# A change to a kernel

A Trainium2 kernel in raw Bass. Each change is traced through the code before it is run; then its result is given, and at the end why.

## The inputs

From the reference program:

~~~python
kernel_name = 'mk_seq_postln_d4_jaxref_r8_6eb67b'
~~~

The reference program's inputs, by name, type and shape:

~~~text
L0_attn_x: float32 [16, 256, 128]
L0_attn_Wq: float32 [128, 128]
L0_attn_bq: float32 [128]
L0_attn_Wk: float32 [128, 128]
L0_attn_bk: float32 [128]
L0_attn_Wv: float32 [128, 128]
L0_attn_bv: float32 [128]
L0_attn_Wo: float32 [128, 128]
L0_attn_bo: float32 [128]
L0_ffn_router_w: float32 [128, 8]
L0_ffn_w1: float32 [8, 128, 512]
L0_ffn_b1: float32 [8, 512]
L0_ffn_w2: float32 [8, 512, 128]
L0_ffn_b2: float32 [8, 128]
L1_attn_W: float32 [384, 128]
L1_attn_b: float32 [384]
L1_ffn_W_r: float32 [128, 128]
L1_ffn_W_k: float32 [128, 128]
L1_ffn_W_v: float32 [128, 128]
L1_ffn_mu_r: float32 [128]
L1_ffn_mu_k: float32 [128]
L2_attn_Wq: float32 [128, 128]
L2_attn_Wk: float32 [128, 128]
L2_attn_Wv: float32 [128, 128]
L2_attn_Wo: float32 [128, 128]
L2_ffn_W_r: float32 [128, 128]
L2_ffn_W_k: float32 [128, 128]
L2_ffn_W_v: float32 [128, 128]
L2_ffn_mu_r: float32 [128]
L2_ffn_mu_k: float32 [128]
L3_attn_W_q: float32 [128, 64]
L3_attn_W_k: float32 [128, 64]
L3_attn_W_v: float32 [128, 64]
L3_attn_W_o: float32 [64, 128]
L3_ffn_gate_w: float32 [16, 128]
L3_ffn_w1: float32 [16, 128, 512]
L3_ffn_w2: float32 [16, 512, 128]
~~~

## The kernel

This version passes the check below. Parts that the changes do not touch are left out, as marked.

~~~python
from contextlib import ExitStack
import numpy as np
import concourse.bass as bass
from concourse import mybir
P = 128
D = 128
SEQS = 16
S = 256
TILES = SEQS * S // P
HEADS = 16
DH = D // HEADS
SLOTS = 4
# ... lines 13 to 31 left out
MATS = ["q0", "k0", "v0", "o0", "q1", "k1", "v1", "r1", "m1", "w1", "q2", "k2", "v2", "o2",
        "r2", "m2", "w2"]
COLS = ["bq0", "bk0", "bq1", "bk1", "mr1", "mk1", "mr2", "mk2"]
ROWS = ["bv0", "bo0", "bv1"]
class Seq:
    def __init__(self, n, slot, least, turn):
        self.n, self.slot, self.least, self.turn = n, slot, least, turn
    def back(self, k):
        return self.n - (k if isinstance(self.n, int) else min(k, self.least))
def sweep(eng, lags, step, n=SEQS, lead=0):
    def peeled(s):
        step(lambda k: Seq(s - k, (s - k) % SLOTS, s - k, (s - k) // SLOTS) if 0 <= s - k < n else None)
    first = lags - 1 + lead
    full = n - first
    for s in range(first):
        peeled(s)
    with eng.Fori(0, full // SLOTS) as i:
        for c in range(SLOTS):
            s0 = first + c
            step(lambda k: Seq(SLOTS * i + (s0 - k), (s0 - k) % SLOTS, s0 - k,
                               i + (s0 - k) // SLOTS))
    for s in range(first + full // SLOTS * SLOTS, n + lags - 1):
        peeled(s)
class Norm:
    def __init__(self, sb, sem, name):
        def slots(what, shape):
            return [sb(f"{what}{name}{i}", shape) for i in range(SLOTS)]
        self.res, self.res_sb = slots("res", [P, 2, D]), sem("res_sb" + name)
# ... lines 60 to 63 left out
        self.ln_x = sem("ln_x" + name)
def behind(at, k):
    return lambda i: at(i + k)
def wait(eng, sem, n):
    if isinstance(n, int) and n <= 0:
        return
    eng.wait_ge(sem, n)
# ... lines 71 to 73 left out
def post_norm_stack(nc, x, mats, cols, rows, router0, pack0,
                    w_l3, wo_l3, gate, pack3, out):
    with ExitStack() as ctx:
        def sb(name, shape, dt=F32, at=ctx):
            return at.enter_context(nc.sbuf_tensor(name, shape, dt))
        def sem(name):
            return ctx.enter_context(nc.semaphore(name))
# ... lines 81 to 88 left out
        ident = sb("ident", [P, P])
        ident16 = sb("ident16", [P, P], BF16)
        ones = sb("ones", [P, P])
        upto = sb("upto", [P, 2, P])
        half_id = sb("half_id", [P, 2, P], BF16)
        hide_k = sb("hide_k", [P, 2, P], BF16)
# ... lines 95 to 100 stand in the diff
        mixed = Norm(sb, sem, "_m")
        res, res_sb, ln_x = every.res, every.res_sb, every.ln_x
        zero_col = sb("zero_col", [P, 1])
        xr = [sb(f"xr{i}", [P, 2, 2, RW]) for i in range(SLOTS)]
        xrt = [sb(f"xrt{i}", [P, S]) for i in range(2)]
        EM = max(E0, E3)
# ... lines 107 to 121 left out
        HALF, HP, MAX_AT = P // 2, HEADS // 2, 6
# ... lines 123 to 141 left out
        with ExitStack() as mem:
# ... lines 143 to 146 left out
            mr = [sb(f"mr{i}", [P, 2, 2, HP], F32, mem) for i in range(2)]
# ... lines 148 to 158 left out
        p1 = psum("p1", [P, 512])
# ... lines 160 to 164 left out
        consts_v = sem("consts_v")
        w_in = sem("w_in")
# ... lines 167 to 173 left out
        xt_sb = sem("xt_sb")
# ... lines 175 to 200 left out
        W_IN = 16 * 8
# ... lines 202 to 207 left out
        def mat(name):
            return wm[:, MATS.index(name), :]
        def col(name):
            return cv[:, COLS.index(name):COLS.index(name) + 1]
        def row(name):
            return rowb[:, ROWS.index(name), :]
        def load_x(sp, q, done, normed):
            if normed == "mixed":
                wait_apart(sp, mixed.ln_x, 2 * (q.n + 1), passed)
            else:
                if normed:
                    wait_apart(sp, ln_x, 2 * (normed - SEQS + q.n + 1), passed)
                else:
                    sp.wait_ge(x_first, 16)
                    if not (isinstance(q.n, int) and q.n < FIRST):
                        sp.wait_ge(x_in, 16)
            wait_apart(sp, xt_ps, done + q.back(3), passed)
# ... lines 225 to 229 left out
        def copy_xt(act, q, done):
            act.wait_ge(xt_ps, done + q.n + 1)
            nc.scalar.copy(xt[q.slot][:, 1:1 + S], p0[:, 0:S]).then_inc(xt_sb, 1)
        def norm_stats(dve, q, done, of=None):
            of = of or every
            dve.wait_ge(of.res_sb, done + q.n + 1)
# ... lines 236 to 240 left out
        def norm_rstd(pool, q, done, of=None):
            of = of or every
            wait_apart(pool, of.ln_mv, 2 * (done + q.n + 1), passed)
            nc.gpsimd.tensor_scalar(of.ve[q.slot][:, :, :], of.mv[q.slot][:, :, 1:2], EPS, None,
                                    ALU.add).then_inc(of.ln_ve, 1)
# ... lines 246 to 248 left out
        def norm_apply(dve, q, done, of=None):
            of = of or every
            dve.wait_ge(of.ln_rs, done + q.n + 1)
            for t in range(2):
                nc.vector.tensor_scalar(xg[:, bass.ds(2 * q.n + t, 1), :], of.res[q.slot][:, t:t + 1, :],
                                        of.mv[q.slot][:, t, 0:1], of.rstd[q.slot][:, t, :],
                                        ALU.subtract, ALU.mult).then_inc(of.ln_x, 1)
# ... lines 256 to 259 left out
        def heads_sync(sp, a, g, n, routed):
            def step(at):
# ... lines 262 to 269 left out
                if (q := at(1)):
                    if a == 0:
                        sp.wait_ge(consts_v, CONSTS_V)
                    sp.wait_ge(stack_zero, SLOTS * (1 if a == 0 else 2))
                    wait_apart(sp, ts_ps, 16 * (a + q.back(3)), passed)
# ... lines 275 to 466 left out
            def step(at):
                for j in range(8):
                    for u in range(2):
                        scores(at(3) if j >= T0 else at(4), (j - T0) % 8, at(2) if j >= M0 else at(3), (j - M0) % 8, u)
                        between(at, j, u)
                    if (q := at(3) if j >= V0 else at(4)):
                        times_v(q, (j - V0) % 8)
# ... lines 474 to 476 left out
        def heads_scalar(act, a, g, causal, routed):
# ... lines 478 to 485 left out
            def step(at):
                for j in range(8):
# ... lines 488 to 498 left out
                    if j == 1 and (q := at(3)):
                        act.wait_ge(mt_ps, a + q.n + 1)
                        wait(act, ts_ps, 16 * (a + q.back(1)))
                        nc.scalar.copy(mt[q.slot % 2][:, :], p0[0:6 * HP, S:2 * S].bitcast(BF16)[:, 0:S]
                                       ).then_inc(mt_sb, 1)
                    if 1 <= j <= 3 and (q := at(0)):
# ... lines 505 to 515 left out
                        else:
                            nc.scalar.copy(to, p1[:, :].rearrange("p (i k) -> p i k", i=2)).then_inc(parts_sb, 1)
                    if j == 7 and (q := at(4)):
                        act.wait_ge(ont_ps, a + q.n + 1)
                        wait(act, y_ps, a + q.back(1))
                        nc.scalar.copy(ont[q.slot % 2][:, :], p0[:, 0:S]).then_inc(ont_sb, 1)
                    if routed and j == 3 and (q := at(6)):
                        act.wait_ge(xrt_ps, q.n + 1)
                        wait(act, lg_ps, q.back(1))
# ... lines 525 to 528 left out
        def heads_vector(dve, a, n, causal, layer, routed):
            def row_max(q, j):
                b, qt = j // 2, j % 2
                if j == 0:
                    wait(dve, m_parts, 4 * (a + q.back(1)))
# ... lines 534 to 539 left out
            def split_max(q):
# ... lines 541 to 543 left out
                wait(dve, mt_ps, a + q.back(1))
                nc.vector.tensor_scalar(mp[s][:, :, :, 0, :], mx[s][:, :, :, :], -1.0, None,
                                        ALU.mult).then_inc(m_parts, 1)
                dve.wait_ge(m_parts, k + 1)
                nc.vector.scalar_tensor_tensor(mr[s][:, :, :, :], mx[s][:, :, :, :], -1.0, mp[s][:, :, :, 0, :],
                                               ALU.mult, ALU.subtract).then_inc(m_parts, 1)
                dve.wait_ge(m_parts, k + 2)
                nc.vector.tensor_copy(mp[s][:, :, :, 1, :], mr[s][:, :, :, :]).then_inc(m_parts, 1)
# ... lines 552 to 554 left out
            def step(at):
                for j in range(8):
# ... lines 557 to 560 left out
                    if j == 4 and (q := at(5)):
                        dve.wait_ge(y_ps, a + q.n + 1)
                        wait(dve, ln_x, 2 * (n + q.back(3)))
                        y = p1[:, S:2 * S].rearrange("p (t d) -> p t d", t=2)
                        if layer == 0:
                            dve.wait_ge(xb_sb, q.n + 1)
                            nc.vector.tensor_tensor(res[q.slot][:, :, :], y, xb[q.slot][:, :, :],
                                                    ALU.add).then_inc(res_sb, 1)
                        else:
                            nc.vector.tensor_tensor(res[q.slot][:, :, :], y,
                                                    xg[:, bass.ds(2 * q.n, 2), :], ALU.add).then_inc(res_sb, 1)
                    if j == 4 and (q := at(5)):
                        norm_stats(dve, q, n)
                    if j == 2 and (q := at(1)):
                        dve.wait_ge(v_ps, a + q.n + 1)
                        for t in range(2):
                            v = p0[:, t * P:t * P + P].rearrange("p (h d) -> p h d", h=HEADS)
                            dst = va[q.slot][:, t, :, 0:DH]
                            if layer == 0:
                                nc.vector.tensor_tensor(dst, v, row("bv0").rearrange("p (h d) -> p h d", h=HEADS),
                                                        ALU.add).then_inc(v_sb, 1)
                            else:
                                nc.vector.tensor_copy(dst, v).then_inc(v_sb, 1)
                    if j == 6 and (q := at(4)):
                        dve.wait_ge(ot_ps, a + q.n + 1)
                        for t, bank in ((0, p0), (1, p1)):
                            o = bank[:, :].rearrange("p (h d) -> p h d", d=32)
                            r = rc[q.slot % 2][:, t, :]
                            if layer == 2:
# ... lines 590 to 595 left out
                        for t, bank in ((0, p0), (1, p1)):
                            dve.wait_ge(o_rc2, 2 * (a + q.n) + t + 1)
                            o = bank[:, :].rearrange("p (h d) -> p h d", d=32)
                            nc.vector.tensor_tensor(on[q.slot % 2][:, t, :].rearrange("p (h d) -> p h d", h=HEADS),
                                                    o[:, :, 0:DH],
                                                    rc[q.slot % 2][:, t, :].unsqueeze(2).to_broadcast([P, HEADS, DH]),
                                                    ALU.mult).then_inc(o_nrm, 1)
# ... lines 603 to 613 left out
            sweep(dve, 9 if routed else 6, step, lead=SLOTS if routed else 0)
        def heads_pool(pool, a, n, layer, routed):
            for i in range(SLOTS):
                nc.gpsimd.memset(qs[i][:, :, :].rearrange("p h k -> p (h k)").bitcast(F32), 0.0).then_inc(stack_zero, 1)
            def step(at):
                if routed and (q := at(8)):
                    wait_apart(pool, place_sb, q.n + 1, passed)
                    number(pool, q, 0, xr[q.slot][:, :, :, D:D + 1])
                    scatter(pool, q, 0, xr[q.slot][:, 0], xs0)
                if layer == 0 and (q := at(3)):
                    pool.wait_ge(x_first, 16)
                    pool.wait_ge(x_in, 16)
                    pool.wait_ge(rows_sb, SPREAD)
                    wait(pool, res_sb, q.back(3))
                    for t in range(2):
                        ins = nc.gpsimd.tensor_tensor(xb[q.slot][:, t:t + 1, :], xg[:, bass.ds(2 * q.n + t, 1), :],
                                                      row("bo0").unsqueeze(1), ALU.add)
                    ins.then_inc(xb_sb, 1)
                if routed and (q := at(8)):
                    scatter(pool, q, 1, xr[q.slot][:, 1], xs0)
                if (q := at(5)):
                    norm_rstd(pool, q, n)
            sweep(pool, 9 if routed else 6, step)
        pt0, pt1, pm0, pm1, po0, po1 = (b[:, i, :] for b in (pt, pm, po) for i in range(2))
        with ExitStack() as mem:
# ... lines 639 to 642 left out
            m1 = [sb(f"m1_{i}", [P, 2], F32, mem) for i in range(2)]
# ... lines 644 to 649 left out
        def single_tensor(pe, g, n):
            def step(at):
                if (q := at(0)):
                    wait(pe, xt_sb, g + q.n)
                    transpose_x(pe, q, g)
                at = behind(at, 1)
                if (q := at(3)):
                    s = q.slot % 2
                    pe.wait_ge(vn_sb, 2 * (q.n + 1))
                    wait(pe, res_sb, n + q.back(1))
# ... lines 660 to 664 left out
                if (q := at(1)):
                    s = q.slot % 2
                    pe.wait_ge(kq_sb, 2 * (q.n + 1))
                    wait(pe, e1_sb, 2 * q.back(1))
# ... lines 669 to 672 left out
                if (q := at(0)):
                    pe.wait_ge(xt_sb, g + q.n + 1)
                    wait(pe, kq_sb, 2 * q.n)
                    xq = xt[q.slot][:, 1:1 + S]
                    pe.matmul(p1[:, 0:S], mat("q1"), xq, start=True, stop=True)
                    pe.matmul(p1[:, S:2 * S], mat("k1"), xq, start=True, stop=True).then_inc(kq_ps, 1)
                    wait(pe, v1_sb, q.n)
                    for t in range(2):
                        last = pe.matmul(pt0[:, t * P:t * P + P], xq[:, t * P:t * P + P], mat("v1"),
                                         start=True, stop=True)
                    last.then_inc(v1_ps, 1)
            sweep(pe, 6, step)
        def single_scalar(act, g):
            def step(at):
                if (q := at(0)):
                    copy_xt(act, q, g)
                at = behind(at, 1)
                if (q := at(1)):
                    s = q.slot % 2
                    act.wait_ge(s1_nb, 2 * q.n + 2)
                    wait(act, y1_ps, q.back(1))
                    for t in range(2):
                        nc.scalar.activation(e1[s][:, t, :], (pt1, pm1)[s][:, t * S:t * S + S], ACT.Exp,
                                             bias=nb1[s][:, t:t + 1], scale=1.0 / D,
                                             accum_out=sum1[s][:, t:t + 1]).then_inc(e1_sb, 1)
                if (q := at(0)):
                    act.wait_ge(kq_ps, q.n + 1)
                    wait(act, s1_ps, q.back(1))
                    for i, b in enumerate(("bq1", "bk1")):
                        nc.scalar.activation(kq[q.slot % 2][:, i, :], p1[:, i * S:i * S + S], ACT.Identity,
                                             bias=col(b)).then_inc(kq_sb, 1)
            sweep(act, 6, step)
        def single_vector(dve, n):
            def step(at):
                at = behind(at, 1)
                if (q := at(2)):
# ... lines 709 to 713 left out
                    for t in range(2):
                        nc.vector.tensor_scalar(vn[s][:, t, :], v1[s][:, t, :], inv1[s][:, t:t + 1], None,
                                                ALU.mult).then_inc(vn_sb, 1)
                if (q := at(1)):
                    s = q.slot % 2
                    dve.wait_ge(s1_ps, q.n + 1)
                    nc.vector.tensor_reduce(m1[s][:, :], (pt1, pm1)[s][:, :].rearrange("p (t k) -> p t k", t=2), AX.X,
                                            ALU.max).then_inc(s1_nb, 1)
                    dve.wait_ge(s1_nb, 2 * q.n + 1)
                    nc.vector.tensor_scalar(nb1[s][:, :], m1[s][:, :], -1.0 / D, None,
                                            ALU.mult).then_inc(s1_nb, 1)
                if (q := at(0)):
                    s = q.slot % 2
                    dve.wait_ge(v1_ps, q.n + 1)
                    wait(dve, vn_sb, 2 * (q.back(1)))
                    nc.vector.tensor_tensor(v1[s][:, :, :], pt0[:, 0:S].rearrange("p (t d) -> p t d", t=2),
                                            row("bv1").unsqueeze(1).to_broadcast([P, 2, D]), ALU.add).then_inc(v1_sb, 1)
                if (q := at(4)):
                    norm_apply(dve, q, n)
                if (q := at(3)):
                    dve.wait_ge(y1_ps, q.n + 1)
                    add_x(dve, q, (po0, po1)[q.slot % 2])
                    norm_stats(dve, q, n)
            return step
        def add_x(dve, q, bank):
# ... lines 739 to 768 stand in the diff
                    for t in range(2):
# ... lines 770 to 805 stand in the diff
                    s = q.slot % 2
                    dve.wait_ge(vf_ps, a + q.n + 1)
                    nc.vector.tensor_tensor(gv[s][:, :, :], pt1[:, 0:S].rearrange("p (t d) -> p t d", t=2),
                                            rs[q.slot][:, :, :], ALU.mult).then_inc(gv_sb, 1)
                    dve.wait_ge(gv_sb, a + q.n + 1)
# ... lines 811 to 828 stand in the diff
                    norm_rstd(pool, q, n)
            sweep(pool, lags, step)
        with ExitStack() as mem:
            qt3 = [sb(f"qt3_{i}", [LD, S], F32, mem) for i in range(2)]
            vt3 = [sb(f"vt3_{i}", [LD, S], F32, mem) for i in range(2)]
            lowt = [sb(f"lowt{i}", [LD, S], F32, mem) for i in range(2)]
            low = [sb(f"low{i}", [P, S], F32, mem) for i in range(2)]
# ... lines 836 to 849 left out
        def linear_tensor(pe, g, n):
            def step(at):
                if (q := at(0)):
                    wait(pe, xt_sb, g + q.n)
                    wait(pe, vt3_sb, q.back(1))
                    transpose_x(pe, q, g)
                ahead = at(0)
                at = behind(at, 1)
# ... lines 858 to 878 left out
                if (q := at(2)):
                    pe.wait_ge(o3_sb, q.n + 1)
                    wait(pe, ot3_sb, q.n)
                    wait(pe, res_sb, n + q.n)
                    pe.transpose(po1[:, 0:P], o3[q.slot % 2][:, :, :].rearrange("p t d -> p (t d)"),
                                 ident[:, :]).then_inc(ot3_ps, 1)
                if (q := at(0)):
                    xq = xt[q.slot][:, 1:1 + S]
                    pe.wait_ge(xt_sb, g + q.n + 1)
                    wait(pe, qt3_sb, q.n)
                    pe.matmul(p1[0:LD, 0:S], wl[:, 0, :], xq, start=True, stop=True)
                    if ahead:
                        pe.wait_ge(xt_sb, g + ahead.n + 1)
                    pe.matmul(p0[0:LD, S:2 * S], wl[:, 2, :], xq, start=True, stop=True).then_inc(t3_ps, 1)
                    wait(pe, tok_sb, q.n)
                    for t in range(2):
                        last = pe.matmul(pt0[:, t * P:t * P + P], xq[:, t * P:t * P + P],
                                         wl[:, 0:2, :].rearrange("p a b -> p (a b)"), start=True, stop=True)
                    last.then_inc(tok_ps, 1)
                if (q := at(2)):
                    pe.wait_ge(ot3_sb, q.n + 1)
                    wait(pe, res_sb, n + q.n)
# ... lines 901 to 905 left out
            sweep(pe, 5, step)
        def linear_scalar(act, g):
            def step(at):
                if (q := at(0)):
                    copy_xt(act, q, g)
                at = behind(at, 1)
                if (q := at(2)):
                    act.wait_ge(ot3_ps, q.n + 1)
                    wait(act, y3_ps, q.back(1))
                    nc.scalar.copy(ot3[q.slot % 2][:, :], po1[:, 0:P]).then_inc(ot3_sb, 1)
                if (q := at(0)):
                    s = q.slot % 2
                    act.wait_ge(t3_ps, q.n + 1)
                    wait(act, a3_ps, q.back(1))
                    nc.scalar.copy(vt3[s][:, :], p0[0:LD, S:2 * S]).then_inc(vt3_sb, 1)
                    act.wait_ge(low_sb, 2 * q.n + 1)
                    wait(act, tok_sb, q.back(1))
                    nc.scalar.activation(elt[s][:, :], lowt[s][:, :], ACT.Exp).then_inc(el_sb, 1)
                    act.wait_ge(low_sb, 2 * q.n + 2)
                    nc.scalar.activation(el[s][:, :], low[s][:, :], ACT.Exp).then_inc(el_sb, 1)
            sweep(act, 5, step, lead=1)
        def linear_vector(dve, n):
            def step(at):
                at = behind(at, 1)
                if (q := at(2)):
                    s = q.slot % 2
                    dve.wait_ge(o3_ps, q.n + 1)
                    nc.vector.tensor_tensor(o3[s][:, :, :], po0[:, 0:2 * LD].rearrange("p (t d) -> p t d", t=2),
                                            inv3[q.slot][:, :].unsqueeze(2).to_broadcast([P, 2, LD]),
                                            ALU.mult).then_inc(o3_sb, 1)
                if (q := at(1)):
                    s = q.slot % 2
                    dve.wait_ge(a3_ps, q.n + 1)
                    nc.vector.tensor_tensor(am[s][:, 0:2, :], pt1[:, 0:S].rearrange("p (a b) -> p a b", a=2),
                                            upto[:, :, :], ALU.mult).then_inc(am_sb, 1)
                    nc.vector.tensor_tensor(am[s][:, 2, :], pt1[:, S:S + P], upto[:, 0, :], ALU.mult).then_inc(am_sb, 1)
                    dve.wait_ge(z3_ps, q.n + 1)
                    nc.vector.tensor_tensor(zq[s][:, :, :], pm0[:, 0:2 * LD].rearrange("p (t d) -> p t d", t=2),
                                            tok[q.slot][:, :, 0, :], ALU.mult).then_inc(zq_sb, 1)
                    dve.wait_ge(zq_sb, q.n + 1)
                    nc.vector.tensor_reduce(den[s][:, :], zq[s][:, :, :], AX.X, ALU.add).then_inc(den_sb, 1)
# ... lines 947 to 951 left out
                if (q := at(0)):
                    s = q.slot % 2
                    dve.wait_ge(t3_ps, q.n + 1)
                    wait(dve, el_sb, 2 * (q.back(1)))
                    nc.vector.tensor_scalar(lowt[s][:, :], p1[0:LD, 0:S], 0.0, None, ALU.min).then_inc(low_sb, 1)
                    dve.wait_ge(tok_ps, q.n + 1)
                    nc.vector.tensor_scalar(low[s][:, :], pt0[:, 0:S], 0.0, None, ALU.min).then_inc(low_sb, 1)
                    dve.wait_ge(el_sb, 2 * q.n + 1)
                    nc.vector.scalar_tensor_tensor(qt3[s][:, :], p1[0:LD, 0:S], 0.0, elt[s][:, :], ALU.max,
                                                   ALU.add).then_inc(qt3_sb, 1)
                    dve.wait_ge(el_sb, 2 * q.n + 2)
                    nc.vector.scalar_tensor_tensor(tok[q.slot][:, :, :, :].rearrange("p a b c -> p (a b c)"),
                                                   pt0[:, 0:S], 0.0, el[s][:, :], ALU.max, ALU.add).then_inc(tok_sb, 1)
                if (q := at(3)):
                    norm_apply(dve, q, n)
                if (q := at(2)):
                    dve.wait_ge(y3_ps, q.n + 1)
                    for t, bank in ((0, pm1), (1, po1)):
                        last = nc.vector.tensor_tensor(res[q.slot][:, t:t + 1, :],
                                                       bank[:, t * P:t * P + P].unsqueeze(1),
                                                       xg[:, bass.ds(2 * q.n + t, 1), :], ALU.add)
                    last.then_inc(res_sb, 1)
                    norm_stats(dve, q, n)
            sweep(dve, 5, step)
        def load_x_routed(sp, g, n, before, each):
            def step(at):
                if (q := at(0)):
                    wait_apart(sp, scattered[q.slot], before // SLOTS + each * q.turn, passed)
                    load_x(sp, q, g, n)
            sweep(sp, 3, step)
        def load_x_only(sp, lags, g, n):
            def step(at):
                if (q := at(0)):
                    load_x(sp, q, g, n)
            sweep(sp, lags, step)
# ... lines 987 to 999 left out
        def route_tensor(pe, a, g, E, rw):
            def step(at):
                if (q := at(0)):
                    wait(pe, xt_sb, g + q.n)
                    transpose_x(pe, q, g)
                if (q := at(1)):
                    ranks_tensor(pe, q, a, E, pt0)
                if (q := at(0)):
                    pe.wait_ge(xt_sb, g + q.n + 1)
                    wait(pe, lg_sb, a + q.n)
                    for t in range(2):
                        last = pe.matmul(p1[:, t * E:t * E + E], xt[q.slot][:, 1 + t * P:1 + t * P + P], rw[:, :],
                                         start=True, stop=True)
                    last.then_inc(lg_ps, 1)
            sweep(pe, 3, step)
        def route_scalar(act, a, g, E):
            def step(at):
                if (q := at(0)):
                    copy_xt(act, q, g)
                if (q := at(1)):
                    exp_gaps(act, q, a, E)
            sweep(act, 3, step)
        def choose(dve, q, a, E, choices, part):
# ... lines 1023 to 1044 left out
            elif part == 5:
                dve.wait_ge(oh_sb, 4 * (k + 1))
                if choices == 2:
                    nc.vector.tensor_tensor(sel[q.slot][:, :, 0:E], oh[s][:, 0, :, 0:E], oh[s][:, 1, :, 0:E],
                                            ALU.add).then_inc(sel_sb, 1)
# ... lines 1050 to 1055 left out
        def put(dve, q, a, E, choices, base, bank, part):
# ... lines 1057 to 1062 left out
            if part == 0:
                dve.wait_ge(seen_sb, sd + 1)
                dve.wait_ge(sel_sb, k + 1)
                nc.vector.tensor_tensor(run[s][:, 0:E], seen[q.slot][:, 0:E], sel[q.slot][:, 0, 0:E],
                                        ALU.add).then_inc(sel2_sb, 1)
            elif part == 1:
                dve.wait_ge(sel2_sb, k + 1)
                nc.vector.tensor_tensor(seen[(q.slot + 1) % SLOTS][:, 0:E], run[s][:, 0:E],
                                        sel[q.slot][:, 1, 0:E], ALU.add).then_inc(seen_sb, 1)
            elif choices == 2:
                e2 = sm[s][:, 0, :]
                if part == 2:
                    dve.wait_ge(rank_ps, k + 1)
                    nc.vector.tensor_tensor(rank[s][:, :, 0:E], r, base[:, :, :], ALU.add).then_inc(rank_sb, 1)
# ... lines 1077 to 1139 left out
            def step(at):
                for part in range(8):
                    if (q := at(0)):
                        choose(dve, q, a, E, choices, part)
                    if (q := at(1)):
                        put(dve, q, a, E, choices, base, pt0[:, 0:2 * E], part)
            sweep(dve, 3, step)
        def ranks_tensor(pe, q, a, E, bank):
# ... lines 1148 to 1150 left out
            s, before = sel[q.slot], seen[q.slot][:, 0:E]
# ... lines 1152 to 1171 left out
            def step(at):
                if (q := at(2)):
                    wait_apart(pool, place_sb, a + q.n + 1, passed)
                    number(pool, q, a, xs[q.slot][:, :, D:D + 1])
                    scatter(pool, q, 0, xs[q.slot], rows)
# ... lines 1177 to 1247 left out
        def experts_sync(sp, a, first):
# ... lines 1249 to 1264 left out
            def step(at):
                if (q := at(1)) and (first or not (isinstance(q.n, int) and q.n < SLOTS)):
                    e = sp.value_load(g_exp[0:1, bass.ds(q.n, 1)], min_val=0, max_val=E0 - 1) if first else q.n
                    wait_apart(sp, yt_sb, a + q.back(3), passed)
                    load_weights(q.slot, e)
                if (q := at(0)):
                    if first:
                        r = sp.value_load(g_off[0:1, bass.ds(q.n, 1)], min_val=0, max_val=E0 * ROOM0 + 7 * S)
                    else:
                        r = q.n * CAP3
                    wait_apart(sp, to_row_sb, a + q.back(3), passed)
                    sp.dma_start(xe[q.slot][:, 0:2, :], rows_in[bass.ds(r, 2 * P), :].rearrange("(t p) d -> p t d", p=P)
                                 ).then_inc(rows_in_sb[q.slot], 16)
                    if not first:
                        sp.dma_start(xe[q.slot][0:T - 2 * P, 2, :], rows_in[bass.ds(r + 2 * P, T - 2 * P), :]
                                     ).then_inc(rows_in_sb[q.slot], 16)
            sweep(sp, 2, step, NG if first else E3, lead=3 if first else SLOTS)
        def experts_tensor(pe, a, T, n):
            hb = [pt0, pt1, pm0, pm1]
            def step(at):
                if (q := at(0)):
                    wait(pe, xet_sb, a + q.n)
                    pe.wait_ge(rows_in_sb[q.slot], 16 * (NG // SLOTS) + 32 * (q.turn + 1) if a else 16 * (q.turn + 1))
                    for i, m in pieces(T):
                        last = pe.transpose(p0[:, i * P:i * P + m], xe[q.slot][0:m, i, 0:D], ident[0:m, 0:m])
                    last.then_inc(xet_ps, 1)
                if (q := at(1)):
                    pe.wait_ge(xet_sb, a + q.n + 1)
                    pe.wait_ge(weights_in[q.slot], 16 * (a // SLOTS + q.turn + 1))
                    for c in range(FC):
                        wait(pe, he_sb, 4 * (a + q.back(1)) + c + 1)
                        pe.matmul(hb[c][:, 0:T], we[q.slot][:, c * P:c * P + P], xet[q.slot % 2][:, 0:T],
                                  start=True, stop=True).then_inc(he_ps, 1)
                if (q := at(2)):
                    wait(pe, yt_sb, a + q.n)
                    pe.wait_ge(he_sb, 4 * (a + q.n + 1))
                    for c in range(FC):
                        last = pe.matmul(po0[:, 0:T], we[q.slot][:, W2_AT + c * D:W2_AT + c * D + D],
                                         he[q.slot % 2][:, c, 0:T], start=(c == 0), stop=(c == FC - 1))
                    last.then_inc(yt_ps, 1)
                if (q := at(3)):
                    pe.wait_ge(yt_sb, a + q.n + 1)
                    wait(pe, ye_sb, a + q.n)
                    for i, m in pieces(T):
                        last = pe.transpose(po1[0:m, i * D:i * D + D], yt[q.slot % 2][:, i * P:i * P + m], ident[:, :])
                    last.then_inc(ye_ps, 1)
            sweep(pe, 4, step, n, lead=0 if a else 1)
        def experts_scalar(act, a, T, n, biased):
            hb = [pt0, pt1, pm0, pm1]
            def step(at):
                if (q := at(1)):
                    wait(act, yt_ps, a + q.back(1))
                    for c in range(FC):
                        act.wait_ge(he_ps, 4 * (a + q.n) + c + 1)
                        nc.scalar.activation(he[q.slot % 2][:, c, 0:T], hb[c][:, 0:T], ACT.Gelu_apprx_tanh,
                                             bias=we[q.slot][:, B1_AT + c:B1_AT + c + 1] if biased else zero_col[:, :]
                                             ).then_inc(he_sb, 1)
            sweep(act, 4, step, n)
        def experts_vector(dve, a, T, n, biased):
# ... lines 1324 to 1326 left out
            def step(at):
                if (q := at(0)):
                    dve.wait_ge(xet_ps, a + q.n + 1)
                    wait(dve, he_ps, 4 * (a + q.back(1)))
                    nc.vector.tensor_copy(xet[q.slot % 2][:, 0:T], p0[:, 0:T]).then_inc(xet_sb, 1)
                if (q := at(2)):
                    dve.wait_ge(yt_ps, a + q.n + 1)
                    wait(dve, ye_ps, a + q.back(1))
                    if biased:
                        nc.vector.tensor_scalar(yt[q.slot % 2][:, 0:T], po0[:, 0:T], we[q.slot][:, B2_AT:B2_AT + 1],
                                                None, ALU.add).then_inc(yt_sb, 1)
                    else:
                        nc.vector.tensor_copy(yt[q.slot % 2][:, 0:T], po0[:, 0:T]).then_inc(yt_sb, 1)
                    wait(dve, grp_out[q.slot], outs + 16 * k * q.turn)
                    for i, j, m in whole:
                        last = nc.vector.tensor_tensor(to_row[q.slot][0:m, i:j].unsqueeze(2), xe[q.slot][0:m, i:j, D:D + 1],
                                                       spare[0:m, q.slot, i:j].unsqueeze(2), ALU.max)
                    last.then_inc(to_row_sb, 1)
                if (q := at(3)):
                    dve.wait_ge(ye_ps, a + q.n + 1)
                    wait(dve, grp_out[q.slot], outs + 16 * k * q.turn)
                    for i, j, m in whole:
                        last = nc.vector.tensor_copy(ye[q.slot][0:m, i:j, :],
                                                     po1[0:m, i * D:j * D].rearrange("p (t d) -> p t d", d=D))
                    last.then_inc(ye_sb, 1)
            sweep(dve, 4, step, n, lead=0 if a else SLOTS)
# ... lines 1353 to 1359 left out
        def experts_pool(pool, a, T, n, rows):
            if a:
                pool.wait_ge(zeroed, 48)
            def step(at):
                if (q := at(3)):
                    pool.wait_ge(to_row_sb, a + q.n + 1)
                    wait_apart(pool, ye_sb, a + q.n + 1, passed)
                    for i, m in pieces(T):
                        pool.indirect_dma_start(
                            out=rows, out_offset=bass.IndirectOffsetOnAxis(ap=to_row[q.slot][0:m, i:i + 1], axis=0),
                            in_=ye[q.slot][0:m, i, :], in_offset=None).then_inc(grp_out[q.slot], 16)
            sweep(pool, 4, step, n, lead=0 if a else SLOTS)
        def combine_sync(sp, a, choices, rows, outs_done, lags, then):
            for s in grp_out:
                sp.wait_ge(s, outs_done)
            def step(at):
                if (q := at(0)):
                    wait_apart(sp, mixed.res_sb, a + q.back(3), passed)
                    for c in range(choices):
                        sp.dma_start(yr[q.slot][:, :, c, :],
                                     rows[bass.ds(SPARE + c * SEQS * S + q.n * S, S), :].rearrange("(t p) d -> p t d", p=P)
                                     ).then_inc(gathered[q.slot], 16)
                then(at)
            sweep(sp, lags, step)
        def combine_pool(pool, a, then=None):
            def step(at):
                if then:
                    then(behind(at, 6))
                if (q := at(3)):
                    norm_rstd(pool, q, a, mixed)
            sweep(pool, 12 if then else 5, step)
        def combine_vector(dve, a, choices, got, then=None):
            def step(at):
                if then:
                    then(behind(at, 6))
                if (q := at(4)):
                    norm_apply(dve, q, a, mixed)
                if (q := at(0)):
                    wait(dve, mixed.res_sb, a + q.back(3))
                    nc.vector.tensor_copy(wrow[q.slot][:, :, 0:choices],
                                          weight[:, bass.ds(2 * q.n, 2), 0:choices]).then_inc(wrow_sb, 1)
                if (q := at(2)):
# ... lines 1402 to 1404 left out
                    if choices == 2:
                        for t in range(2):
                            nc.vector.scalar_tensor_tensor(part[q.slot % 2][:, t:t + 1, :], yr[q.slot][:, t, 0:1, :],
                                                           wrow[q.slot][:, t, 0:1], src[:, t:t + 1, :],
                                                           ALU.mult, ALU.add).then_inc(part_sb, 1)
                        dve.wait_ge(part_sb, 2 * (q.n + 1))
                        src = part[q.slot % 2][:, :, :]
                    for t in range(2):
                        last = nc.vector.scalar_tensor_tensor(mixed.res[q.slot][:, t:t + 1, :],
                                                              yr[q.slot][:, t, choices - 1:choices, :],
                                                              wrow[q.slot][:, t, choices - 1:choices],
                                                              src[:, t:t + 1, :], ALU.mult, ALU.add)
                    last.then_inc(mixed.res_sb, 1)
                    norm_stats(dve, q, a, mixed)
            sweep(dve, 12 if then else 5, step)
# ... lines 1420 to 1432 left out
        N = SEQS
        CONSTS_V = 3 * SLOTS + 3 + SLOTS + 3
        block = ctx.enter_context(nc.Block())
        @block.sync
        def _(sp):
            sp.dma_start(xg[:, 0:2 * FIRST, :], x[0:2 * FIRST].rearrange("t p d -> p t d")).then_inc(x_first, 16)
            sp.dma_start(wm[:, :, :], mats.rearrange("p (m d) -> p m d", d=D)).then_inc(w_in, 16)
            sp.dma_start(cv[:, :], cols).then_inc(w_in, 16)
            sp.dma_start(row1[:, :], rows).then_inc(w_in, 16)
            sp.dma_start(rw0[:, :], router0).then_inc(w_in, 16)
            sp.dma_start(rw3[:, :], gate).then_inc(w_in, 16)
            sp.dma_start(wl[:, :, :], w_l3.rearrange("p (m d) -> p m d", d=LD)).then_inc(w_in, 16)
            for t in range(2):
                sp.dma_start(wo[t * LD:t * LD + LD, :], wo_l3).then_inc(w_in, 16)
# ... lines 1447 to 1457 left out
            load_x_combined(sp, N)
            load_x_only(sp, 4, 2 * N, 2 * N)
            heads_sync(sp, N, 3 * N, 3 * N, False)
            load_x_only(sp, 4, 4 * N, 4 * N)
            load_x_only(sp, 4, 5 * N, 5 * N)
            load_x_routed(sp, 6 * N, 6 * N, 64 * N, 32)
            experts_sync(sp, NG, False)
            store_out(sp, N)
        @block.tensor
        def _(pe):
            pe.wait_ge(w_in, W_IN)
            pe.wait_ge(consts, CONSTS)
            pe.wait_ge(consts_v, CONSTS_V)
            pe.matmul(po0[:, 0:3 * D], ones[0:1, :], row1[:, :], start=True, stop=True)
            by_half(po1[:, 0:2], ident[:, :], cv[:, 0:2]).then_inc(rows_ps, 1)
            pe.wait_ge(rows_sb, SPREAD)
            heads_tensor(pe, 0, 0, False, 0, True)
# ... lines 1475 to 1489 stand in the diff
            heads_scalar(act, N, 3 * N, True, False)
            mixing_scalar(act, N, 4 * N, 2)
            linear_scalar(act, 5 * N)
            route_scalar(act, N, 6 * N, E3)
            experts_scalar(act, NG, CAP3, E3, False)
        @block.vector
        def _(dve):
            for i in range(SLOTS):
                nc.vector.memset(va[i][:, :, :, DH:DH + 1], 1.0).then_inc(consts_v, 1)
                nc.vector.memset(va[i][:, :, :, DH + 1:], 0.0).then_inc(consts_v, 1)
                nc.vector.memset(xt[i][:, 0:1], 0.0).then_inc(consts_v, 1)
            dve.wait_ge(consts, 2)
            nc.vector.tensor_scalar(minus_id[:, :], ident16[:, :], -1.0, None, ALU.mult).then_inc(consts_v, 1)
            nc.vector.tensor_reduce(max_row[:, :], ident[:, :].rearrange("p (g r) -> p g r", g=2)[:, :, MAX_AT:MAX_AT + 3 * DH:DH],
                                    AX.XY, ALU.add).then_inc(consts_v, 1)
            dve.wait_ge(consts_v, CONSTS_V - SLOTS - 4)
            nc.vector.tensor_scalar(max_row[:, :], max_row[:, :], float(np.uint32(0x3F803F80).view(np.float32)), None,
                                    ALU.mult).then_inc(consts_v, 1)
            dve.wait_ge(consts_v, CONSTS_V - SLOTS - 3)
            for i in range(SLOTS):
                nc.vector.tensor_copy(ks[i][:, :, :].rearrange("p h k -> p (h k)").bitcast(F32),
                                      max_row[:, :].to_broadcast([P, HP * S // 2])).then_inc(consts_v, 1)
            dve.wait_ge(w_in, W_IN)
            for name in ("q0", "q2"):
                nc.vector.tensor_scalar(mat(name), mat(name), float(DH) ** -0.5, None, ALU.mult).then_inc(consts_v, 1)
            nc.vector.tensor_scalar(omu[:, :], cv[:, COLS.index("mr1"):COLS.index("mr1") + 4], -1.0, 1.0,
                                    ALU.mult, ALU.add).then_inc(consts_v, 1)
# ... lines 1517 to 1519 left out
            nc.vector.tensor_scalar(bias[:, 0:1], po1[:, 0:1], float(DH) ** -0.5, None, ALU.mult).then_inc(rows_sb, 1)
            nc.vector.tensor_copy(bias[:, 1:2], po1[:, 1:2]).then_inc(rows_sb, 1)
            dve.wait_ge(rows_sb, SPREAD)
            dve.wait_ge(consts_v, CONSTS_V)
            dve.wait_ge(x_first, 16)
            dve.wait_ge(x_in, 16)
            count_from_zero()
            heads_vector(dve, 0, 0, False, 0, True)
# ... lines 1528 to 1536 stand in the diff
            experts_vector(dve, NG, CAP3, E3, False)
            combine_vector(dve, N, 1, 32 * N)
        @block.gpsimd
        def _(pool):
            g = nc.gpsimd
            for t, v in ((ident, 0.0), (ones, 1.0), (upto, 1.0), (hide_k, 0.0), (hide_q, HIDE), (half, -0.5),
# ... lines 1543 to 1575 left out
                g.iota(xr[i][:, :, :, D:D + 1], [[SEQS * S, 2], [P, 2], [0, 1]], base=SPARE + (i - SLOTS) * S,
                       channel_multiplier=1, **ig).then_inc(consts, 1)
                g.iota(xs[i][:, :, D:D + 1], [[P, 2], [0, 1]], base=SPARE + (i - SLOTS) * S,
                       channel_multiplier=1, **ig).then_inc(consts, 1)
            g.iota(spare[:, :, :], [[4 * P, SLOTS], [P, 4]], base=0, channel_multiplier=1, **ig).then_inc(consts, 1)
            pool.wait_ge(consts, CONSTS + 2 * SLOTS + 1)
# ... lines 1582 to 1590 stand in the diff
            combine_pool(pool, N)
_INS = ["x", "mats", "cols", "rows", "router0", "pack0", "w_l3", "wo_l3", "gate", "pack3"]
def kernel(**inputs):
    import numpy as _np
    import concourse.bacc as _bacc
    from concourse import mybir as _mybir
# ... lines 1597 to 1639 left out
~~~

## The check

Each version is built for the chip and then run in the instruction-level simulator with its race detector on. The run must end, and the outputs must be finite and agree with the reference within bounds. A version can fail by a data race, a semaphore race, a deadlock, NaN or inf, wrong values, a read of memory that it has not written, or a refusal by the build. The simulator fills memory that was never written with NaN and refuses most reads of bytes that still belong to an earlier tile.

## Change 1, to the kernel above

~~~diff
--- before.py
+++ after.py
@@ -95,6 +95,7 @@
         hide_q = sb("hide_q", [P, 2, P], BF16)
         half = sb("half", [P, 2])
         omu = sb("omu", [P, 4])
+        w_before = sb("w_before", [P, 4, D])
         xs = [sb(f"xs{i}", [P, 2, RW]) for i in range(SLOTS)]
         xt = [sb(f"xt{i}", [P, 1 + S]) for i in range(SLOTS)]
         every = Norm(sb, sem, "")
@@ -739,30 +740,29 @@
             nc.vector.tensor_tensor(res[q.slot][:, :, :], bank[:, 0:S].rearrange("p (t d) -> p t d", t=2),
                                     xg[:, bass.ds(2 * q.n, 2), :], ALU.add).then_inc(res_sb, 1)
         with ExitStack() as mem:
-            mix = [sb(f"mix{i}", [P, 2, S], F32, mem) for i in range(2)]
-            before = [sb(f"before{i}", [P, 2, S], F32, mem) for i in range(2)]
             rs = [sb(f"rs{i}", [P, 2, D], F32, mem) for i in range(SLOTS)]
             kr = [sb(f"kr{i}", [P, S], F32, mem) for i in range(2)]
             ka = [sb(f"ka{i}", [P, S], F32, mem) for i in range(2)]
             gv = [sb(f"gv{i}", [P, 2, D], F32, mem) for i in range(2)]
-        before_sb, mix_sb, r_ps, k_ps = sem("before_sb"), sem("mix_sb"), sem("r_ps"), sem("k_ps")
+        mix_w, r_ps, k_ps = sem("mix_w"), sem("r_ps"), sem("k_ps")
         r_sb, kr_sb, ka_sb, vf_ps, gv_sb = sem("r_sb"), sem("kr_sb"), sem("ka_sb"), sem("vf_ps"), sem("gv_sb")
-        def mixing_tensor(pe, a, g, layer):
+        def mixing_weights(act):
+            act.wait_ge(w_in, W_IN)
+            act.wait_ge(consts_v, CONSTS_V)
+            kinds = (("r1", "mr1"), ("m1", "mk1"), ("r2", "mr2"), ("m2", "mk2"))
+            for i, (w, mu) in enumerate(kinds):
+                nc.scalar.mul(w_before[:, i, :], mat(w), omu[:, i:i + 1]).then_inc(mix_w, 1)
+            act.wait_ge(mix_w, 4)
+            for w, mu in kinds:
+                nc.scalar.mul(mat(w), mat(w), col(mu)).then_inc(mix_w, 1)
+        def mixing_tensor(pe, a, g, n, layer):
+            now = [mat(f"{w}{layer}") for w in "rm"]
+            before = [w_before[:, 2 * layer - 2 + c, :] for c in range(2)]
+            pe.wait_ge(mix_w, 8)
             def step(at):
                 if (q := at(0)):
                     wait(pe, xt_sb, g + q.n)
                     transpose_x(pe, q, g)
-                at = behind(at, 1)
-                if (q := at(1)):
-                    s = q.slot % 2
-                    pe.wait_ge(mix_sb, 2 * (a + q.n + 1))
-                    wait(pe, r_sb, a + q.n)
-                    for t in range(2):
-                        last = pe.matmul(p1[:, t * P:t * P + P], mix[s][:, 0, t * P:t * P + P], mat(f"r{layer}"),
-                                         start=True, stop=True)
-                    last.then_inc(r_ps, 1)
-                    wait(pe, kr_sb, a + q.n)
-                    pe.matmul(pt0[:, 0:S], mat(f"m{layer}"), mix[s][:, 1, :], start=True, stop=True).then_inc(k_ps, 1)
                 if (q := at(2)):
                     pe.wait_ge(ka_sb, a + q.n + 1)
                     wait(pe, gv_sb, a + q.n)
@@ -770,36 +770,40 @@
                         last = pe.matmul(pt1[:, t * P:t * P + P], ka[q.slot % 2][:, t * P:t * P + P],
                                          mat(f"w{layer}"), start=True, stop=True)
                     last.then_inc(vf_ps, 1)
-            sweep(pe, 5, step)
+                if (q := at(1)):
+                    x_now, x_before = xt[q.slot][:, 1:1 + S], xt[q.slot][:, 0:S]
+                    pe.wait_ge(xt_sb, g + q.n + 1)
+                    wait(pe, kr_sb, a + q.n)
+                    pe.matmul(pt0[:, 0:S], now[1], x_now, start=True, stop=False)
+                    pe.matmul(pt0[:, 0:S], before[1], x_before, start=False, stop=True).then_inc(k_ps, 1)
+                    wait(pe, r_sb, a + q.n)
+                    if isinstance(q.n, int) and q.n == 0:
+                        pe.wait_ge(res_sb, n)
+                    for t in range(2):
+                        r = p1[:, t * P:t * P + P]
+                        pe.matmul(r, x_now[:, t * P:t * P + P], now[0], start=True, stop=False)
+                        last = pe.matmul(r, x_before[:, t * P:t * P + P], before[0], start=False, stop=True)
+                    last.then_inc(r_ps, 1)
+            sweep(pe, 4, step)
         def mixing_scalar(act, a, g, layer):
             def step(at):
                 if (q := at(0)):
                     copy_xt(act, q, g)
-                    act.wait_ge(xt_sb, g + q.n + 1)
-                    wait(act, mix_sb, 2 * (a + q.back(1)))
-                    for c in range(2):
-                        nc.scalar.mul(before[q.slot % 2][:, c, :], xt[q.slot][:, 0:S],
-                                      omu[:, 2 * layer - 2 + c:2 * layer - 1 + c]).then_inc(before_sb, 1)
-                at = behind(at, 1)
                 if (q := at(1)):
+                    s = q.slot % 2
+                    act.wait_ge(k_ps, a + q.n + 1)
+                    wait(act, ka_sb, a + q.back(1))
+                    nc.scalar.activation(kr[s][:, :], pt0[:, 0:S], ACT.Relu).then_inc(kr_sb, 1)
                     act.wait_ge(r_ps, a + q.n + 1)
+                    wait(act, gv_sb, a + q.back(3))
                     nc.scalar.activation(rs[q.slot][:, :, :], p1[:, 0:S].rearrange("p (t d) -> p t d", t=2),
                                          ACT.Sigmoid).then_inc(r_sb, 1)
-                    act.wait_ge(k_ps, a + q.n + 1)
-                    wait(act, ka_sb, a + q.back(1))
-                    nc.scalar.activation(kr[q.slot % 2][:, :], pt0[:, 0:S], ACT.Relu).then_inc(kr_sb, 1)
-            sweep(act, 5, step)
-        def mixing_vector(dve, a, g, n, layer):
-            def step(at):
-                at = behind(at, 1)
-                if (q := at(0)):
-                    s = q.slot % 2
-                    wait(dve, k_ps, a + q.back(1))
-                    for c, mu in ((0, "mr"), (1, "mk")):
-                        dve.wait_ge(before_sb, 2 * (a + q.n) + 1 + c)
-                        nc.vector.scalar_tensor_tensor(mix[s][:, c, :], xt[q.slot][:, 1:1 + S],
-                                                       col(f"{mu}{layer}"), before[s][:, c, :],
-                                                       ALU.mult, ALU.add).then_inc(mix_sb, 1)
+                    act.wait_ge(kr_sb, a + q.n + 1)
+                    wait(act, vf_ps, a + q.back(1))
+                    nc.scalar.activation(ka[s][:, :], kr[s][:, :], ACT.Square).then_inc(ka_sb, 1)
+            sweep(act, 4, step)
+        def mixing_vector(dve, a, n):
+            def step(at):
                 if (q := at(3)):
                     norm_apply(dve, q, n)
                 if (q := at(2)):
@@ -811,18 +815,12 @@
                     nc.vector.tensor_tensor(res[q.slot][:, :, :], gv[s][:, :, :], xg[:, bass.ds(2 * q.n, 2), :],
                                             ALU.add).then_inc(res_sb, 1)
                     norm_stats(dve, q, n)
-            sweep(dve, 5, step)
-        def mixing_pool(pool, a, n):
-            def step(at):
-                at = behind(at, 1)
-                if (q := at(1)):
-                    s = q.slot % 2
-                    pool.wait_ge(kr_sb, a + q.n + 1)
-                    wait(pool, vf_ps, a + q.back(1))
-                    nc.gpsimd.tensor_tensor(ka[s][:, :], kr[s][:, :], kr[s][:, :], ALU.mult).then_inc(ka_sb, 1)
+            sweep(dve, 4, step)
+        def mixing_pool(pool, n):
+            def step(at):
                 if (q := at(2)):
                     norm_rstd(pool, q, n)
-            sweep(pool, 5, step)
+            sweep(pool, 4, step)
         def norm_pool(pool, n, lags, lag):
             def step(at):
                 if (q := at(lag)):
@@ -1475,15 +1473,16 @@
             list_tensor(pe)
             experts_tensor(pe, 0, S, NG)
             single_tensor(pe, N, N)
-            mixing_tensor(pe, 0, 2 * N, 1)
+            mixing_tensor(pe, 0, 2 * N, 2 * N, 1)
             heads_tensor(pe, N, 3 * N, True, 2, False)
-            mixing_tensor(pe, N, 4 * N, 2)
+            mixing_tensor(pe, N, 4 * N, 4 * N, 2)
             linear_tensor(pe, 5 * N, 5 * N)
             route_tensor(pe, N, 6 * N, E3, rw3)
             experts_tensor(pe, NG, CAP3, E3)
         @block.scalar
         def _(act):
             heads_scalar(act, 0, 0, False, True)
+            mixing_weights(act)
             experts_scalar(act, 0, S, NG, True)
             single_scalar(act, N)
             mixing_scalar(act, 0, 2 * N, 1)
@@ -1528,9 +1527,9 @@
             list_vector(dve)
             experts_vector(dve, 0, S, NG, True)
             combine_vector(dve, 0, 2, 0, then=single_vector(dve, N))
-            mixing_vector(dve, 0, 2 * N, 2 * N, 1)
+            mixing_vector(dve, 0, 2 * N)
             heads_vector(dve, N, 3 * N, True, 2, False)
-            mixing_vector(dve, N, 4 * N, 4 * N, 2)
+            mixing_vector(dve, N, 4 * N)
             linear_vector(dve, 5 * N)
             dve.wait_ge(wt_sb, 5 * N)
             route_vector(dve, N, E3, 1, base3)
@@ -1582,9 +1581,9 @@
             heads_pool(pool, 0, 0, 0, True)
             experts_pool(pool, 0, S, NG, yd0)
             combine_pool(pool, 0, then=lambda at: (q := at(4)) and norm_rstd(pool, q, N))
-            mixing_pool(pool, 0, 2 * N)
+            mixing_pool(pool, 2 * N)
             heads_pool(pool, N, 3 * N, 2, False)
-            mixing_pool(pool, N, 4 * N)
+            mixing_pool(pool, 4 * N)
             norm_pool(pool, 5 * N, 5, 3)
             route_pool(pool, N, xs3)
             experts_pool(pool, NG, CAP3, E3, yd3)
~~~

### Trace

1. The diff in order.
- Adds permanent `w_before` [P,4,D], 2048 bytes per partition.
- Drops `mix` and `before` (8 KiB) from the mixing scope, so `rs`, `kr`, `ka`, `gv` move down 8 KiB. Semaphores `before_sb`, `mix_sb` go; `mix_w` comes.
- New `mixing_weights` on ScalarE: writes `w_before`, then scales four matrices of `wm` in place.
- `mixing_tensor`: accumulated pairs into `pt0` (k) and `p1` (r), new wait on `res_sb`, 4 lags.
- `mixing_scalar`: Relu, Sigmoid, Square into `kr`, `rs`, `ka`.
- `mixing_vector` loses the mixes; `mixing_pool` loses the square.
- Calls follow the new signatures.

2. Algebra. The old operand was x·mu + before·(1−mu), per input channel, which is the partition. Scaling rows of the weight by `col(mu)` and `omu[:, i:i + 1]` gives the same sum. `omu` covers four columns from "mr1": mr1, mk1, mr2, mk2. `kinds` has the order r1, m1, r2, m2. `2 * layer - 2 + c` gives 0,1 for layer 1 and 2,3 for layer 2, with c=0 for r and 1 for k. The matmuls use `now[1]`, `before[1]` for k and `now[0]`, `before[0]` for r. The mapping holds.

3. Who writes these bytes first? `wm` arrives under `w_in`. CONSTS_V = 12+3+4+3 = 22. The increments are 12 memsets, 1 `minus_id`, 2 `max_row`, 4 `ks`, 2 scaled matrices and 1 `omu`, total 22, so `omu` is covered. The four reads for `w_before` raise `mix_w` to 4, `act.wait_ge(mix_w, 4)` separates them from the in-place writes, and PE waits for 8. The printed readers of r1, m1, r2, m2 are only the mixing matmuls. Closed.

4. Column 0 of `xt` is read by PE as `xt[q.slot][:, 0:S]`. It is memset to 0 under `consts_v`, on which PE waited, and `copy_xt` writes only 1:1+S. An fp32 start at element 1 is a multiple of 4 bytes. Closed.

5. Accumulation bits. For k: start=True then start=False on the same 256 columns. For r: t=0 pair, then t=1 pair in the same bank. The second start clears the bank's bits, not its data, as the Trainium skill's PSUM page states, and the t=0 pair is complete by then. No group is left open across another's start. Values hold.

6. Loop trace with 4 lags: first=3, peeled s=0,1,2, then 13//4=3 trips (s=3..14), then s=15..18.
- PE at s: transpose(s), vf(s-2), k and r(s-1).
- ACT: copy(s), Relu(s-1), Sigmoid(s-1), Square(s-1).
- DVE: apply(s-3), gv(s-2), stats(s-2). Pool: rstd(s-2).

At s=1, PE k(0) needs `xt_sb` g+1, from copy(0). r(0) needs `res_sb` n. For layer 1 that is 32, reached by `add_x` of the last single sequence, whose `y1_ps` PE has already issued. For layer 2 it is 64, the end of heads. Neither depends on a later PE instruction.
At s=7, vf(5) needs ka(5) from ACT step 6 and gv(4) from DVE step 6; k(6) needs kr(5); Relu(6) needs ka(4) done; Square(6) needs `vf_ps` a+6-1, so vf(4) is done. Every wait points to an earlier step or earlier in the same step. At s=17, vf(15) needs ka(15) from step 16. No cycle.

7. Slot reuse. `kr` has two: `ka_sb` ≥ a+q-1 means Square(q-2) finished reading. `ka` has two: `vf_ps` ≥ a+q-1 covers vf(q-2). `rs` has four: `gv_sb` ≥ a+q-3 covers gv(q-4). In the loop q=4i+2 has least 2, so the wait is a+4i, stricter; gv(q-3) belongs to a step already served. Square reads `kr` after `kr_sb` a+q+1. `xt(q)` overwrites slot q-4 after transpose(q), which follows k/r(q-2) on PE. Closed.

8. PSUM. `pt0`: k(q) waits for Relu(q-1). `p1`: r(q) waits for `r_sb`. `pt1`: vf(q) waits for gv(q-1). Entering layer 2, is `p1[:, S:2S]` still being read by DVE as heads' y(15)? The wait `res_sb` ≥ 64 before r(0) closes that. Entering layer 1, the `p1` reads are covered by `kq_sb` and the `pt0` read by the chain v1, vn, y1. Leaving mixing, PE's vf(15) waits `ka_sb`; that Square follows the Sigmoid in ScalarE's strict FIFO, so `p1` has been read before the next layer writes it.

9. Moved buffers. New offsets: `rs` 0–4 KiB, `kr` 4–6, `ka` 6–8, `gv` 8–10. Linear overlays `qt3` 0–2, `vt3` 2–4, `lowt` 4–6, `low` 6–8. Is ACT's write of `vt3[0]` over `rs[2]` ordered after DVE's read for sequence 14? It waits `t3_ps` ≥ 1; PE issued t3(0) after vf(15), which waited for `gv_sb` N+15, hence gv(14). Ordered.
`vt3[1]` over `rs[3]`: t3(1) waits `qt3_sb` ≥ 1, a DVE result that comes after gv(15). Ordered.
`lowt` over `kr`: both Squares precede vf(15), hence t3(0). `low` over `ka`: PE's reads precede `tok_ps`. `qt3` is written by DVE itself, which after its own `rs` reads waited on `gv_sb`. ACT's `elt` and `el` writes wait on `low_sb`, also a DVE result.

10. Single to mixing: the first ACT write follows k(0) on PE, after the last y1 matmul. That matmul had waited on `vn_sb` 32, so the DVE reads of `v1`, `inv1`, `m1` and `sum1` are over. Heads to mixing 2: k(0) follows PE's y(15), which needs `ont`, and through it the normalisation.

11. Mixing 1 to heads: pool's `qs` memsets follow its last rstd, which waited on `ln_mv` of sequence 15, so all `rs` and `gv` reads are over. SP's DMAs wait on `stack_zero`. ScalarE's first `parts` copy could precede gv(15); whether its target overlaps `rs[3]` or `gv[1]` is in left-out lines, so this stays open without evidence against the change.

12. Legality. `nc.scalar.mul` with a [P,1] operand was in use before; Square is an ACT function, and the move takes work off Pool, which has no PSUM operand here. The scope shrinks by 8 KiB and 2 KiB is added permanently; the sum cannot be formed. Signatures match all calls.

13. Weighing: counts, values, PSUM and slots close. The riskiest access is ACT's `vt3` write over the moved `rs`, closed by `wait(pe, gv_sb, a + q.n)` and `wait(pe, qt3_sb, q.n)`. The remaining exposure is the unseen heads layout. The forecast is a pass.

Verdict before the run: it passes the check (chance of passing: 84 in 100).

### Result

The version passed the check. It also gave the right result on a Trainium2 chip.

## Why change 1 passed

A near version failed with a data race:

~~~text
PsumBankConflict: PSUM bank conflict (core 0): PE WRITE(p1) and the earlier DVE READ(p1) both use PSUM bank 1, partitions 0-31, and nothing orders them: the earlier instruction is DVE instruction #2198 and engine PE is only synchronized with DVE instructions through #2197.
Prior Instruction I-18937 : DVE TensorTensor wait:S[ln_x]>=120 out=[dt.float32@res3_set:[[256, 128], [1, 256]]] in=[dt.float32@p1_set+256:[[512, 128], [1, 256]], dt.float32@xg_set+3840:[[4096, 128], [1, 256]]] op=AluOpType.add  update:S[res_sb]++1
[cut]
~~~

From that version to this one:

~~~diff
--- before.py
+++ after.py
@@ -756,5 +756,5 @@
             for w, mu in kinds:
                 nc.scalar.mul(mat(w), mat(w), col(mu)).then_inc(mix_w, 1)
-        def mixing_tensor(pe, a, g, layer):
+        def mixing_tensor(pe, a, g, n, layer):
             now = [mat(f"{w}{layer}") for w in "rm"]
             before = [w_before[:, 2 * layer - 2 + c, :] for c in range(2)]
@@ -778,4 +778,6 @@
                     pe.matmul(pt0[:, 0:S], before[1], x_before, start=False, stop=True).then_inc(k_ps, 1)
                     wait(pe, r_sb, a + q.n)
+                    if isinstance(q.n, int) and q.n == 0:
+                        pe.wait_ge(res_sb, n)
                     for t in range(2):
                         r = p1[:, t * P:t * P + P]
@@ -1472,7 +1474,7 @@
             experts_tensor(pe, 0, S, NG)
             single_tensor(pe, N, N)
-            mixing_tensor(pe, 0, 2 * N, 1)
+            mixing_tensor(pe, 0, 2 * N, 2 * N, 1)
             heads_tensor(pe, N, 3 * N, True, 2, False)
-            mixing_tensor(pe, N, 4 * N, 2)
+            mixing_tensor(pe, N, 4 * N, 4 * N, 2)
             linear_tensor(pe, 5 * N, 5 * N)
             route_tensor(pe, N, 6 * N, E3, rw3)
~~~

The place most open to breaking is PSUM bank `p1` on entry to the second mixing layer. DVE's last heads addition reads `p1[:, S:2 * S]`, and PE's first r matmul then writes `p1[:, 0:S]`. These are different columns of one bank, so a PE write against a DVE read still conflicts.

The near version's message names this pair. `S[ln_x]>=120` is 2·(48+12), `xg_set+3840` is 2·15·128 and `res3` is slot 3, so the reader is sequence 15 of heads layer 2. PE was synchronized only through DVE #2197, one short of #2198. The first `wait(pe, r_sb, a + q.n)` asks for 16, already met by mixing layer 1.

Before the change, `pe.wait_ge(mix_sb, 2 * (a + q.n + 1))` gave the order. DVE raised `mix_sb` after its heads work, and the change removes that wait.

`pe.wait_ge(res_sb, n)` restores it. `res_sb` gains 16 each from heads 0, single, mixing 1 and heads 2, so `n` = 4N = 64 covers #2198's own increment. At layer 1 `n` is 32. The guard `isinstance(q.n, int) and q.n == 0` is met in the peeled step s=1. The rule, from the PSUM page and the message, is that accesses by two engines to one bank and quadrant must be ordered.

The trace in hindsight. Step 8 decided the case: it asked whether heads' y(15) is still being read and closed that with "The wait `res_sb` ≥ 64 before r(0)". That is the pair and the line of the near version's run. Step 6 had the counts 32 and 64 right. Step 13 ranked `vt3` over the moved `rs` as riskiest; the near run shows `p1` was the thinner place.

Step 11 left the heads `parts` overlap open on left-out lines. The pass shows no race there in the simulator, and the chip run gave a right result without proving the order. Step 12 could not form the space sum; the build settles that it fits. Step 10 leaned on the partly left-out normalisation.

To carry over. When a change removes a DVE-to-PE wait at a layer start, check which earlier DVE reads of each PSUM bank it also covered, other columns of the bank included, and confirm that a remaining or a new wait covers the last such read.
